# A change to a kernel

A Trainium2 kernel in raw Bass. Each change is traced through the code before it is run; then its result is given, and at the end why.

## The inputs

From the reference program:

~~~python
kernel_name = 'mk_decoder_preln_d2_seqx_r8_58d4a9'
~~~

The reference program's inputs, by name, type and shape:

~~~text
x: float32 [4, 512, 128]
ctx_1024: float32 [4, 32, 128]
fside_BxSxS2_0: float32 [4, 512, 32]
mask_Bx1xS2_ik0: int32 [4, 1, 32]
mask_BxSxS2_ik1: int32 [4, 512, 32]
L0_attn_w_qkv: float32 [128, 384]
L0_attn_wo: float32 [128, 128]
L0_attn_lambda_q1: float32 [8]
L0_attn_lambda_q2: float32 [8]
L0_attn_lambda_k1: float32 [8]
L0_attn_lambda_k2: float32 [8]
L0_attn_norm_w: float32 [16, 8]
L0_ffn_gate_w: float32 [8, 128]
L0_ffn_gate_up_proj: float32 [8, 128, 256]
L0_ffn_down_proj: float32 [8, 128, 128]
L1_attn_Wq: float32 [128, 1024]
L1_attn_Wk: float32 [128, 256]
L1_attn_Wv: float32 [128, 256]
L1_attn_Wo: float32 [1024, 128]
L1_xattn_wq_k: float32 [128, 128]
L1_xattn_wq_b: float32 [128]
L1_xattn_wk_k: float32 [128, 128]
L1_xattn_wk_b: float32 [128]
L1_xattn_wv_k: float32 [128, 128]
L1_xattn_wv_b: float32 [128]
L1_xattn_wo_k: float32 [128, 128]
L1_xattn_wo_b: float32 [128]
L1_ffn_wg_red: float32 [16, 128]
L1_ffn_wg: float32 [8, 16]
L1_ffn_w1: float32 [8, 128, 512]
L1_ffn_b1: float32 [8, 512]
L1_ffn_w2: float32 [8, 512, 128]
L1_ffn_b2: float32 [8, 128]
~~~

## The kernel

This version passes the check below. Parts that the changes do not touch are left out, as marked.

~~~python
from contextlib import ExitStack
import concourse.bass as bass
from concourse import mybir
F32 = mybir.dt.float32
BF16 = mybir.dt.bfloat16
I32 = mybir.dt.int32
ALU = mybir.AluOpType
ACT = mybir.ActivationFunctionType
AX_X = mybir.AxisListType.X
P = 128
B, S, D = 4, 512, 128
SB = S // P
NT = B * SB
KEYS = 32
E = 8
# ... lines 16 to 23 left out
def wait(eng, sem, value):
    if isinstance(value, int) and value <= 0:
        return
    eng.wait_ge(sem, value)
# ... lines 28 to 32 left out
class Scope:
# ... lines 34 to 44 left out
    def sem(self, name):
        self.sems.append(self.nc.alloc_semaphore(f"{self.prefix}_{name}"))
        return self.sems[-1]
    def block(self):
        return self.ctx.enter_context(self.nc.Block())
class Chain:
    def __init__(self, eng, sem):
        self.eng, self.sem, self.n = eng, sem, 0
    def __call__(self, ins):
        self.n += 1
        ins.then_inc(self.sem, 1)
        self.eng.wait_ge(self.sem, self.n)
class LayerNorm:
    EPS = 1e-5
    def __init__(self, sc, g, psum, rows=None, tag="ln", first=0):
# ... lines 60 to 65 left out
        self.stat, self.aggr, self.eps = sc.sem(tag + "_stat"), sc.sem(tag + "_aggr"), sc.sem(tag + "_eps")
        self.rstd_s, self.norm = sc.sem(tag + "_rstd"), sc.sem(tag + "_norm")
        self.turned, self.xt = sc.sem(tag + "_turned"), sc.sem(tag + "_xt")
        self.shift, self.shift_s = sc.sb(tag + "_shift", [P, NT]), sc.sem(tag + "_shift")
        self.shifted = {}
    def vector_stats(self, dve, x_ready=None, batches=range(B)):
        for b in batches:
            if x_ready is not None:
                x_ready(dve, b)
            for n in range(SB * b, SB * b + SB):
                dve.bn_stats(self.stats[:, n, :], self.g.X[:, n, :]).then_inc(self.stat, 1)
# ... lines 77 to 79 left out
    def gpsimd(self, pool, batches=range(B)):
        for b in batches:
            t = slice(SB * b, SB * b + SB)
            pool.wait_ge(self.aggr, SB * (b + 1 - self.first))
            pool.tensor_scalar(self.ve[:, t], self.mv[:, t, 1], self.EPS, None, ALU.add).then_inc(self.eps, 1)
            pool.wait_ge(self.eps, b + 1 - self.first)
            pool.tensor_tensor(self.rstd[:, t], self.ve[:, t], self.g.mhalf[:, 0:SB], ALU.pow).then_inc(self.rstd_s, 1)
    def vector_norm(self, dve, batches=range(B)):
        for b in batches:
            dve.wait_ge(self.rstd_s, b + 1 - self.first)
            for n in range(SB * b, SB * b + SB):
                dve.tensor_scalar(self.rows[:, n, 0:D], self.g.X[:, n, :], self.mv[:, n, 0:1],
                                  self.rstd[:, n:n + 1], ALU.subtract, ALU.mult).then_inc(self.norm, 1)
    def gpsimd_bias(self, pool, batches=range(B)):
        for b in batches:
            t = slice(SB * b, SB * b + SB)
            pool.wait_ge(self.rstd_s, b + 1)
            pool.tensor_tensor(self.shift[:, t], self.mv[:, t, 0], self.rstd[:, t], ALU.mult).then_inc(self.shift_s, 1)
            self.shifted[b] = 2 * len(self.shifted) + 2
            pool.wait_ge(self.shift_s, self.shifted[b] - 1)
            pool.tensor_scalar(self.shift[:, t], self.shift[:, t], -1.0, None, ALU.mult).then_inc(self.shift_s, 1)
    def scalar_norm(self, act, batches=range(B), shifted=None):
        for b in batches:
            act.wait_ge(self.rstd_s, b + 1)
            act.wait_ge(self.shift_s, (shifted or self.shifted)[b])
            for n in range(SB * b, SB * b + SB):
                act.activation(self.rows[:, n, 0:D], self.g.X[:, n, :], ACT.Identity, bias=self.shift[:, n:n + 1],
                               scale=self.rstd[:, n:n + 1]).then_inc(self.norm, 1)
    def tensor(self, pe, batches=range(B)):
        for b in batches:
            pe.wait_ge(self.norm, SB * (b + 1 - self.first))
            wait(pe, self.xt, b + 1 - self.first - len(self.psum))
            for t in range(SB):
                last = pe.transpose(self.psum[b % len(self.psum)][:, t * P:(t + 1) * P], self.rows[:, SB * b + t, 0:D],
                                    self.g.ident[:, :])
            last.then_inc(self.turned, 1)
    def scalar(self, act, batches=range(B)):
        for b in batches:
            act.wait_ge(self.turned, b + 1 - self.first)
            act.activation(self.g.XT[:, b * S:(b + 1) * S], self.psum[b % len(self.psum)][:, :], ACT.Copy
                           ).then_inc(self.xt, 1)
    def vector_copy(self, dve, b):
        dve.wait_ge(self.turned, b + 1)
        dve.tensor_copy(self.g.XT[:, b * S:(b + 1) * S], self.psum[b % len(self.psum)][:, :]).then_inc(self.xt, 1)
    def ready(self, eng, b):
        eng.wait_ge(self.xt, b + 1 - self.first)
FH = 512
FC = FH // P
GD = 16
# ... lines 129 to 145 left out
def stage_front(nc, g, dram):
    with ExitStack() as ctx:
        sc = Scope(nc, ctx, "a0")
# ... lines 149 to 160 left out
        x_in = [sc.sem(f"x_in{b}") for b in range(B)]
        placed = {n: sc.sem("placed_" + n) for n in ("pool", "act", "dve")}
        (w_in, const, tok0, tok1, qkv, s_hi, s_v, s_rest, s_mid, s_lo, small_in, s_small, s_smallc, lam_in, lam, split,
         spread_out) = (
            sc.sem(n) for n in ("w_in", "const", "q_padded", "k_padded", "qkv", "hi_done", "v_done", "rest_done",
# ... lines 166 to 175 left out
        probs = sc.sb("probs", [P, 8, S])
# ... lines 177 to 181 left out
        o_sb = sc.sb("o_sb", [P, S])
# ... lines 183 to 195 left out
        quarter = [rows[0][:, 0, :], rows[0][:, 1, :], rows[1][:, 0, :], rows[1][:, 1, :]]
        own = [quarter[3], quarter[0], quarter[1], quarter[0]]
        y_ps = [quarter[0], quarter[1], quarter[2], quarter[0]]
        ln = LayerNorm(sc, g, own)
        ln2 = LayerNorm(sc, g, own, tag="ln2")
        lp = LayerNorm(sc, g, [quarter[0], turned[2], acc[:, :], turned[2]], tag="lp")
# ... lines 202 to 204 left out
        bias = sc.sb("bias", [P, B, KEYS])
        cw = sc.sb("cw", [P, B, SB, KEYS])
        cmax = sc.sb("cmax", [P, B, SB])
        csum = sc.sb("csum", [P, B, SB])
        cwt = sc.sb("cwt", [P, B, P])
# ... lines 210 to 226 stand in the diff
            "biased", "max", "shifted", "exp", "sum", "cross_recip", "w_turned", "w_copied", "cross_out", "cross_residual"))
        (row_in, row_out, turn_in, turn_out, cut, nm, pv, os_, rl, vgs, comb, pc, vzero) = (
            sc.sem(n) for n in (
                "rows_filled", "rows_read", "turned_filled", "turned_read", "shift_cut", "shift_placed", "pv_done",
                "acc_copied", "recip_done", "v_placed", "combined", "pool_chain", "v_zeroed"))
# ... lines 232 to 238 left out
        def placements(n, which, part, buf):
            tok, slots, col = {"q": (g.q_tok, Q_SLOTS, 0), "k": (g.k_tok, K_SLOTS, D)}[which]
# ... lines 241 to 243 left out
            return [(dst[:, :, :, s0:s0 + step * (count - 1) + 1:step, :], spread(src, 3, count))
                    for s0, count, step in slots[part]]
        def single_placements(n, which, part, buf):
# ... lines 247 to 283 left out
        def _(sp):
# ... lines 285 to 288 left out
            sp.dma_start(wqkv[:, :], dram["L0_attn_w_qkv"]).then_inc(w_in, 16)
            for n, name in enumerate(("L0_attn_lambda_q1", "L0_attn_lambda_k1", "L0_attn_lambda_q2",
                                      "L0_attn_lambda_k2")):
                sp.dma_start(lamv[:, n, :], dram[name].partition_broadcast(P)).then_inc(lam_in, 16)
            for b in range(1, B):
                load_x(b)
            sp.dma_start(ctx_rows[:, :, :], dram["ctx_1024"].rearrange("b k d -> k b d")).then_inc(small_in, 16)
            sp.dma_start(gw[:, :], dram["L0_ffn_gate_w"]).then_inc(small_in, 16)
            for name in g.weights:
                dst, src = g.weights[name]
                sp.dma_start(dst, src).then_inc(g.w_in[name], 16)
            for n in ("wk", "wv", "wq", "wo"):
                sp.dma_start(g.c1[n][:, :], dram[f"L1_xattn_{n}_k"]).then_inc(g.c1_in, 16)
            for n in ("bv", "bo"):
                sp.dma_start(g.c1[n][:, :], dram[f"L1_xattn_w{n[1]}_b"].partition_broadcast(P)).then_inc(g.c1_in, 16)
            for i, n in enumerate(("wq_b", "wk_b")):
                sp.dma_start(g.c1_bqk[:, i:i + 1], dram["L1_xattn_" + n].rearrange("(p a) -> p a", a=1)
                             ).then_inc(g.c1_in, 16)
            for dst, name in ((g.c1_mask, "mask_BxSxS2_ik1"), (g.c1_gp, "fside_BxSxS2_0")):
                sp.dma_start(dst[:, :, :], dram[name].rearrange("b (t p) k -> p (b t) k", p=P)).then_inc(g.c1_in, 16)
            for b in range(B):
                sp.dma_start(nw[:, QUADS * b:QUADS * b + QUADS, :, :].rearrange("p g h d -> p (g h) d"),
                             g.dram["L0_attn_norm_w"].partition_broadcast(P)).then_inc(nw_in, 16)
            sp.dma_start(mask[:, :, :], g.dram["mask_Bx1xS2_ik0"].rearrange("b o k -> (o b) k").partition_broadcast(P)
                         ).then_inc(mask_in, 16)
            sp.wait_ge(zero, 1)
            for t in range(SB):
                sp.dma_start(diag[KEYS * t:KEYS * t + KEYS, :, t, :],
                             g.dram["ctx_1024"].rearrange("b k d -> k b d")).then_inc(diag_in, 16)
            sp.dma_start(wgu[:, :, :], g.dram["L0_ffn_gate_up_proj"].rearrange("e p f -> p e f")).then_inc(m0_in, 16)
            sp.dma_start(wdn[:, :, :], g.dram["L0_ffn_down_proj"].rearrange("e p d -> p e d")).then_inc(m0_in, 16)
            sp.dma_start(g.a1_wv[:, :], g.dram["L1_attn_Wv"]).then_inc(g.a1_wv_in, 16)
            load_heads(sp, g, 0)
            load_heads(sp, g, 1)
            sp.wait_ge(blank_s, 2)
            for n in range(SLOTS1 // BLANK):
# ... lines 325 to 330 stand in the diff
                pe.wait_ge(turn_out, turn_item(i + 1, ("exp", 4 * tb + 3)) + 1 + TURNS0 * r)
                if tb == 0:
                    if i == 0:
                        lp.ready(pe, 2)
# ... lines 335 to 337 left out
                for j in range(4):
                    last = pe.matmul(acc[32 * j:32 * j + 32, :], vg[i % 2][:, tb, j // 2, :],
                                     probs[:, (tb % 2) * 4 + j, :], start=(tb == 0 and i % 2 == 0),
# ... lines 341 to 366 left out
            def turn_tile(i, r, k):
                n = turn_item(i, ("exp", k))
                if k == 0:
                    pe.wait_ge(turn_out, turn_item(i - 1, ("shift", 0)) + 1 + TURNS0 * r)
# ... lines 371 to 396 left out
            def y_of(b):
                pe.wait_ge(g.w_in["wo0"], 16)
                wait(pe, laid, b - 1)
                if b < B - 1:
                    pe.wait_ge(comb, QUADS // 2 * (b + 1))
                else:
                    pe.wait_ge(comb, QUADS // 2 * B - 1)
                    pe.wait_ge(last_done, 1)
                pe.wait_ge(row_out, ALL_ROWS)
                if b == B - 1:
                    pe.wait_ge(rt.shifted, 2)
                for t in range(SB):
                    last = pe.matmul(y_ps[b][:, t * P:(t + 1) * P],
                                     cat[:, b, 2 * t:2 * t + 2, :, :].rearrange("p d g w -> p (d g w)"),
                                     g.wo0[:, :], start=True, stop=True)
                last.then_inc(s_y, 1)
            def rows_turn(b):
                wait(pe, s_res, b)
                ln.tensor(pe, (b,))
            def logits_of(b):
                ln.ready(pe, b)
                for t in range(SB):
                    n = SB * b + t
                    last = pe.matmul(own[b][:, t * KEYS:(t + 1) * KEYS], g.XT[:, n * P:(n + 1) * P],
                                     g.ctx_t[:, KEYS * b:KEYS * b + KEYS], start=True, stop=True)
                last.then_inc(s_lg, 1)
            def cross_turn(b):
                pe.wait_ge(s_e, b + 1)
                pe.transpose(own[b][:, 0:P], cw[:, b].rearrange("p t k -> p (t k)"), g.ident[:, :]).then_inc(s_w, 1)
            def cross_of(b):
                pe.wait_ge(s_wt, b + 1)
                pe.wait_ge(diag_in, 16 * SB)
                pe.matmul(own[b], cwt[:, b, :], diag[:, b].rearrange("p t d -> p (t d)"), start=True, stop=True
# ... lines 430 to 435 stand in the diff
                    ln2.ready(pe, b)
                for n in range(SB * batches[0], SB * batches[-1] + SB):
                    c = (n - SB * batches[0]) * E
                    last = pe.matmul(bank[:, c:c + E], g.XT[:, n * P:(n + 1) * P], g.gwt[:, :], start=True, stop=True)
                last.then_inc(rt.logit_s, 1)
            def gate_up(t):
                b, e, k = t // E, t % E, t % 2
                if e == 0:
# ... lines 444 to 464 stand in the diff
                        turn_tile(i, r, k)
                    if (i, k) == (-1, 13):
                        lp.tensor(pe, (1,))
                    if (i, k) == (0, 3):
                        pe.wait_ge(s_smallc, 2)
                        lp.tensor(pe, (2,))
                    if (i, k) == (0, 7):
                        lp.ready(pe, 1)
                        lp.tensor(pe, (3,))
                    if (i, k) == (0, 14):
                        lp.ready(pe, 3)
                    if k == 11 and i in LATER:
                        later_tile(i, r)
                    if (i, k) in ((N - 1, 11), (N - 1, 14), (N, 1)):
                        y_of(((N - 1, 11), (N - 1, 14), (N, 1)).index((i, k)))
                    if (i, k) in ((N, 8), (N, 13), (N + 1, 1)):
                        rows_turn(((N, 8), (N, 13), (N + 1, 1)).index((i, k)))
                    if (i, k) in ((N, 12), (N, 15), (N + 1, 14)):
                        logits_of(((N, 12), (N, 15), (N + 1, 14)).index((i, k)))
# ... lines 484 to 520 left out
            for n in range(SB):
# ... lines 522 to 525 left out
                pe.matmul(first_bank[n % 2][:, 0:3 * D], g.XT[:, n * P:(n + 1) * P], wqkv[:, :],
                          start=True, stop=True).then_inc(qkv, 1)
            pe.wait_ge(small_in, 32)
            for b in range(B):
                pe.transpose(acc[:, KEYS * b:KEYS * b + KEYS], ctx_rows[:, b, :], g.ident[0:KEYS, 0:KEYS])
            pe.transpose(acc[:, P:P + E], gw[:, :], g.ident[0:E, 0:E]).then_inc(s_small, 1)
# ... lines 532 to 536 left out
            rows_turn2(0)
            pe.wait_ge(m0_in, 32)
            pe.wait_ge(turn_out, ALL_TURNS)
            pe.wait_ge(os_, N // 2)
            for t in range(T):
                gate_up(t)
                if t:
                    down_of(t - 1)
# ... lines 545 to 576 stand in the diff
            v = g.k_tok[:, :, :, :].rearrange("p i t (j w) -> p (i t j) w", w=W0)
            dve.memset(v[:, :, SHIFT:SHIFT + 3], 1.0).then_inc(tok1, 1)
            dve.memset(v[:, :, SHIFT + 3:W0], 0.0).then_inc(tok1, 1)
            lp.vector_stats(dve, lambda e, b: e.wait_ge(x_in[b], 16), (0,))
            lp.vector_norm(dve, (0,))
# ... lines 582 to 627 left out
            def residual(b):
                dve.wait_ge(s_y, b + 1)
                x = g.X[:, SB * b:SB * b + SB, :]
                dve.tensor_tensor(x, x, y_ps[b].rearrange("p (t d) -> p t d", d=D), ALU.add).then_inc(s_res, 1)
                dve.wait_ge(s_res, b + 1)
                ln.vector_stats(dve, None, (b,))
            def soften(b):
                dve.wait_ge(s_lg, b + 1)
                dve.wait_ge(s_bias, 1)
                dve.scalar_tensor_tensor(out=cw[:, b], in0=own[b][:, 0:SB * KEYS].rearrange("p (t k) -> p t k", k=KEYS),
                                         scalar=float(D) ** -0.5, in1=spread(bias[:, b, :], 1, SB), op0=ALU.mult,
                                         op1=ALU.add).then_inc(s_l1, 1)
                dve.wait_ge(s_l1, b + 1)
                dve.tensor_reduce(cmax[:, b, :], cw[:, b], AX_X, ALU.max, negate=True).then_inc(s_nm, 1)
                dve.wait_ge(s_nm, b + 1)
                dve.tensor_tensor(cw[:, b], cw[:, b], spread(cmax[:, b, :], 2, KEYS), ALU.add).then_inc(s_z, 1)
            def cross_sum(b):
                dve.wait_ge(s_e, b + 1)
                dve.reduce_sum(csum[:, b, :], cw[:, b], AX_X).then_inc(s_sum, 1)
                dve.wait_ge(s_sum, b + 1)
                dve.reciprocal(csum[:, b, :], csum[:, b, :]).then_inc(s_r, 1)
            def cross_add(b):
                dve.wait_ge(s_o, b + 1)
                dve.wait_ge(s_r, b + 1)
                for t in range(SB):
                    x = g.X[:, SB * b + t, :]
                    last = dve.scalar_tensor_tensor(out=x, in0=own[b][:, t * D:(t + 1) * D],
                                                    scalar=csum[:, b, t:t + 1], in1=x, op0=ALU.mult, op1=ALU.add)
                last.then_inc(s_x, 1)
            def stats2(b):
                dve.wait_ge(s_x, b + 1)
                ln2.vector_stats(dve, None, (b,))
# ... lines 660 to 688 left out
            def last_pair_tail():
                link = pair_link
                pairs = both[:, :, :, :, :].rearrange("p h t u d -> p (h t u) d")
                dve.wait_ge(last_rt, 1)
                link(dve.tensor_tensor(pairs, pairs, spread(rms[:, :], 2, HD0), ALU.mult))
                for u in range(2):
                    n = N - 2 + u
                    last = dve.tensor_tensor(cat[:, n // QUADS, :, n % QUADS, :].rearrange("p d (h t) -> p h t d", t=SB),
                                             both[:, :, :, u, :], spread(nw[:, n, :, :], 2, SB), ALU.mult)
                last.then_inc(last_done, 1)
            route_link = Chain(dve, rt.chain)
            def hidden(t):
                k = t % 2
                dve.wait_ge(s_si, t + 1)
                dve.wait_ge(s_u, t + 1)
# ... lines 704 to 720 stand in the diff
            ln.vector_copy(dve, 2)
            cross_sum(1)
            ln2.vector_norm(dve, (0,))
            cross_add(1)
            stats2(1)
            soften(2)
            rt.shift(dve, route_link, 0, 0, SB, route_logits(own[0], SB))
            for t in range(T):
                hidden(t)
                if t == 0:
                    rt.softmax(dve, route_link, 0, 0, SB)
                    rt.first(dve, route_link, 0, SB)
                    rt.second(dve, route_link, 0, SB)
                if t == 1:
# ... lines 735 to 793 stand in the diff
                act.wait_ge(s_mid, n + 1)
                for dst, src in single_placements(n, "q", "mid", mid):
                    act.activation(dst, src, ACT.Copy)
                act.wait_ge(s_lo, n + 1)
                for dst, src in single_placements(n, "k", "lo", lo):
                    last = act.activation(dst, src, ACT.Copy)
# ... lines 800 to 803 left out
            for n in range(SB):
                k = n % 2
                act.wait_ge(qkv, n + 1)
                act.activation(g.v_tok[:, 0:QUADS, n, :],
                               first_bank[k][:, 2 * D:3 * D].rearrange("p (g w) -> p g w", g=QUADS), ACT.Copy).then_inc(s_v, 1)
                wait(act, placed["pool"], n - 1)
                wait(act, s_rest, n - 1)
                act.activation(hi[:, k, :], first_bank[k][:, 0:2 * D], ACT.Copy).then_inc(s_hi, 1)
# ... lines 812 to 816 left out
            act.activation(g.ctx_t[:, :], acc[:, 0:P], ACT.Copy).then_inc(s_smallc, 1)
            act.activation(g.gwt[:, :], acc[:, P:P + E], ACT.Copy).then_inc(s_smallc, 1)
            lp.scalar(act, (1, 2, 3))
            def copy_acc(i, r):
                act.wait_ge(pv, 4 * (i - 1) + 4 * SIX * r)
                act.activation(o_sb[:, :], acc[:, :], ACT.Copy).then_inc(os_, 1)
            def body(i, r):
                if has_out(i) and not has_turn(i):
                    copy_acc(i, r)
                for what, k in turn_items(i):
# ... lines 827 to 833 left out
                    if what == "exp":
# ... lines 835 to 837 left out
                        act.activation(probs[:, (tb % 2) * 4 + j, :], turned[n % 3][:, :], ACT.Exp,
                                       scale=float(HD0) ** -0.5).then_inc(turn_out, 1)
# ... lines 840 to 843 left out
                    elif what == "out":
                        wait(act, used, (i - 3) // 2 + SIX // 2 * r)
                        act.activation(o_tok[:, :, :],
                                       turned[n % 3][:, :].rearrange("p (n w) -> p n w", w=32)[:, :, 0:2 * HW],
                                       ACT.Copy).then_inc(turn_out, 1)
                    elif what == "later":
                        t = LATER[i] - SB
                        wait(act, spread_out, t - 1)
                        act.activation(later[t % 2][:, :], turned[n % 3][:, 0:3 * D], ACT.Copy).then_inc(turn_out, 1)
                    else:
                        act.activation(q2[i % 2][:, :], turned16[n % 3][:, 0:S], ACT.Copy).then_inc(turn_out, 1)
# ... lines 855 to 857 left out
            def cross_copy(b):
                act.wait_ge(s_w, b + 1)
                act.activation(cwt[:, b, :], own[b][:, 0:P], ACT.Copy).then_inc(s_wt, 1)
            def silu_of(t):
                k = t % 2
# ... lines 863 to 907 stand in the diff
            pool.memset(g.ident[:, :], 0.0).then_inc(const, 1)
            pool.wait_ge(const, 2)
            pool.affine_select(out=g.ident[:, :], in_=g.ident[:, :], compare_op=ALU.not_equal, fill=1.0, base=0,
                               pattern=[[-1, P]], channel_multiplier=1).then_inc(const, 1)
            pool.wait_ge(const, 3)
            pool.tensor_copy(g.ident16[:, :], g.ident[:, :]).then_inc(const, 1)
            pool.iota(g.rank[:, :], pattern=[[-1, E]], base=E, channel_multiplier=0,
                      allow_small_or_imprecise_dtypes=True).then_inc(const, 1)
            v = g.q_tok[:, :, :, :].rearrange("p i t (j w) -> p (i t j) w", w=W0)
# ... lines 917 to 921 left out
            pool.memset(blank[:, :, :], 0.0).then_inc(blank_s, 1)
            pool.wait_ge(blank_s, 1)
            pool.memset(blank[:, :, D], float(NT * P)).then_inc(blank_s, 1)
# ... lines 925 to 968 left out
            def body(i, r):
                if has_row(i):
# ... lines 971 to 979 left out
                    pool.tensor_copy(qs[u][:, :, :], g.q_tok[:, i + SIX * r, :, :]).then_inc(cut, 1)
# ... lines 981 to 1019 left out
                if has_norm(i) and i < N + 2:
# ... lines 1021 to 1039 left out
                    for u in range(2):
                        n = 2 * m + u + SIX * r
                        dst = cat[:, n // QUADS, :, n % QUADS, :] if isinstance(n, int) else by_unit[:, n, :, :]
                        last = pool.tensor_tensor(dst.rearrange("p d (h t) -> p h t d", t=SB),
                                                  both[:, :, :, u, :], spread(nw[:, n, :, :], 2, SB), ALU.mult)
# ... lines 1045 to 1072 stand in the diff
        self.p = sc.sb("rt_p", [P, NT, E])
        self.t = sc.sb("rt_t", [P, NT, E])
        self.pick = [sc.sb(f"rt_pick{i}", [P, NT, E]) for i in range(2)]
        self.v = sc.sb("rt_v", [P, NT])
        self.score = sc.sb("rt_score", [P, NT])
        self.route = sc.sb("route", [P, E, NT])
        self.logit_s, self.shifted, self.exp, self.chain, self.done = (
            sc.sem(n) for n in ("rt_logits", "rt_shifted", "rt_exp", "rt_chain", "rt_done"))
    def scalar(self, act, group, n0, n1):
        act.wait_ge(self.shifted, group + 1)
        act.activation(self.p[:, n0:n1, :], self.p[:, n0:n1, :], ACT.Exp).then_inc(self.exp, 1)
    def shift(self, dve, link, group, n0, n1, logits):
        p, v = self.p[:, n0:n1, :], self.v[:, n0:n1]
        dve.wait_ge(self.logit_s, group + 1)
        link(dve.tensor_reduce(v, logits, AX_X, ALU.max, negate=True))
        dve.tensor_tensor(p, logits, spread(v, 2, E), ALU.add).then_inc(self.shifted, 1)
# ... lines 1089 to 1107 left out
    def weigh(self, dve, link, n0, n1, eps):
# ... lines 1109 to 1112 left out
        for last in (False, True):
# ... lines 1114 to 1118 left out
        dve.tensor_tensor(self.route[:, :, n0:n1].rearrange("p e n -> p n e"), p, spread(v, 2, E), ALU.mult
                          ).then_inc(self.done, 1)
# ... lines 1121 to 1136 left out
def stage_attention1(nc, g):
    with ExitStack() as ctx:
        sc = Scope(nc, ctx, "a1")
# ... lines 1140 to 1143 left out
        ln = LayerNorm(sc, g, turn, first=B - 1)
# ... lines 1145 to 1160 left out
        copied = [sc.sem(f"turn_copied{j}") for j in range(2)]
        (wo_in, cz, v_mm, v_ev, vcp, pj, pje, s_s, mx, ex, ri, scl, tps, pvs, cte, ys, ye) = (
            sc.sem(n) for n in (
                "wo_in", "causal_ready", "v_projected", "v_copied", "v_placed", "projected", "proj_copied",
                "scores", "max", "exp", "recip", "divided", "turned", "pv", "context_copied", "y", "residual"))
        small_in, hm = sc.sem("small_in"), sc.sem("constants")
# ... lines 1167 to 1190 left out
        def _(sp):
# ... lines 1192 to 1203 left out
            def body(i, r):
                if i + 2 < N:
                    sp.wait_ge(pj, projection(i, 2) + 1 + ALL_PJ * r)
# ... lines 1207 to 1252 left out
        def _(pe):
# ... lines 1254 to 1309 left out
            def y_of(i, r):
                pe.wait_ge(cte, PAIRS * (i + 1) + ALL_PV * r)
                for sb in range(SB):
                    for p in range(PAIRS):
                        w = wo[:, GROUP * both(i) + quarter_of(i, p), :]
                        last = pe.matmul(misc[:, sb * P:(sb + 1) * P], ct[p][:, sb * P:(sb + 1) * P], w,
                                         start=(p == 0), stop=(p == PAIRS - 1))
                last.then_inc(ys, 1)
# ... lines 1318 to 1346 left out
        def _(act):
            act.activation(warm[:, :], g.mhalf[:, 0:1], ACT.Exp)
            def copy_projection(i, r, which):
                act.wait_ge(pj, projection(i, which) + 1 + ALL_PJ * r)
                if which == 0:
                    act.activation(k_s[i // 2 % 2][:, :], misc[:, :], ACT.Copy, scale=float(HD1) ** -0.5).then_inc(pje, 1)
                else:
                    act.activation(q_s[i % 2][which - 1][:, :], misc[:, :], ACT.Copy).then_inc(pje, 1)
            copy_projection(0, 0, 0)
            copy_projection(0, 0, 1)
            for n in range(NT):
# ... lines 1358 to 1360 left out
                act.activation(vals[:, HKV * (n // SB):HKV * (n // SB) + HKV, n % SB, :],
                               score[n // 2 % 2][:, n % 2, 0:HKV * HD1].rearrange("p (h d) -> p h d", h=HKV),
                               ACT.Copy).then_inc(v_ev, 1)
# ... lines 1364 to 1370 left out
            def copy_turn(i, r, it, j):
# ... lines 1372 to 1374 left out
                act.activation(pt[p][j][:, 0:sb + 1, sb * P:(sb + 1) * P],
                               turn[j][:, 0:(sb + 1) * P].rearrange("p (a s) -> p a s", s=P),
                               ACT.Copy).then_inc(copied[j], 1)
            def copy_context(i, r, p):
                act.wait_ge(pvs, PAIRS * i + p + 1 + ALL_PV * r)
                wait(act, ys, i + TURN * r)
                act.activation(ct[p][:, :], acc[:, :], ACT.Copy).then_inc(cte, 1)
# ... lines 1382 to 1447 left out
def stage_cross1_mixture1(nc, g, out):
    with ExitStack() as ctx:
        sc = Scope(nc, ctx, "c1")
# ... lines 1451 to 1455 left out
        ln = LayerNorm(sc, g, [proj, proj])
# ... lines 1457 to 1468 left out
        on = [sc.sb(f"on{i}", [P, SB, D]) for i in range(2)]
        ot = [sc.sb(f"ot{i}", [P, S]) for i in range(2)]
        (hm, vz, s_bias, c4, s_kt, s_ktc, s_kd, s_v, s_vd, s_q, s_qc, s_lg, s_l1, s_nm, s_z, s_e, s_sum,
         s_r, s_w, s_wt, s_wtc, s_o, s_on, s_ot, s_otc, s_y, s_x, s_xb) = (sc.sem(n) for n in (
# ... lines 1473 to 1477 left out
        ln2 = LayerNorm(sc, g, [proj], rows=xe, tag="lm")
# ... lines 1479 to 1482 left out
        up = [bank.rearrange("p (f q) -> p f q", q=P) for bank in flat[2:4]]
        xps = [flat[4], flat[5]]
        down = [tail[:, :], proj[:, :]]
# ... lines 1486 to 1488 left out
        wgu = sc.sb("wgu", [E, GD])
# ... lines 1490 to 1517 left out
        hid = [sc.sb(f"hid{i}", [P, FC, P]) for i in range(2)]
# ... lines 1519 to 1522 left out
        xs_in = [sc.sem(f"xs_in{t}") for t in range(TILES1)]
        back = [sc.sem(f"back{b}") for b in range(B)]
        y_out = [sc.sem(f"y_out{i}") for i in range(4)]
        (prep, wn, wnd, prep_c, r_logit, r_shift, r_exp, s_pick, s_rank, chain, s_pos, s_rts, s_rtt, s_rttc, s_bo, s_bx,
         s_map, s_b1, scat, s_id, s_xp, s_xc, s_w1, s_up, s_h, s_dn, s_ys, s_fin, stored) = (sc.sem(n) for n in (
# ... lines 1528 to 1531 left out
        s_b2, s_res = sc.sem("bias_row"), sc.sem("residual_row")
        T = TILES1
# ... lines 1534 to 1542 left out
        def _(sp):
            sp.wait_ge(s_map, 2)
            sp.wait_ge(scat, 16 * NT)
            for t in range(T):
                first = sp.value_load(row_i[0:1, t:t + 1], min_val=0, max_val=SLOTS1 - P)
                sp.dma_start(xs[:, t, :], xs_d[bass.ds(first, P), :]).then_inc(xs_in[t], 16)
            for i in range(4):
                sp.wait_ge(y_out[i], 16 * len(range(i, T, 4)))
        @block.gpsimd
        def _(pool):
# ... lines 1553 to 1566 left out
            for step in range(STEPS):
# ... lines 1568 to 1581 left out
                if step % SB == 2 and step // SB < B:
                    b = step // SB
                    pool.wait_ge(ln.norm, SB * (b + 1))
# ... lines 1585 to 1611 left out
        def _(pe):
# ... lines 1613 to 1615 left out
            def project(b):
                ln.ready(pe, b)
                pe.matmul(proj[:, :], g.c1["wq"][:, :], g.XT[:, b * S:(b + 1) * S], start=True, stop=True).then_inc(s_q, 1)
            def logits_of(s):
                b, t = batch(s), s % SB
                if t == 0:
                    pe.wait_ge(s_qc, b + 1)
                    pe.wait_ge(s_kd, b + 1)
                wait(pe, s_l1, s - 1)
                pe.matmul(logits[s % 2][:, :, :].rearrange("p h k -> p (h k)"), qt[:, b, t * P:(t + 1) * P],
                          kd[:, b].rearrange("p h k -> p (h k)"), start=True, stop=True).then_inc(s_lg, 1)
            def route_logits(b):
                pe.wait_ge(s_l1, NT if b else NT - 1)
                wait(pe, s_pos, b - 1)
                ln2.ready(pe, b)
                for k in range(SB):
                    n = SB * b + k
                    last = pe.matmul(gate_ps[b][:, k * E:(k + 1) * E], g.XT[:, n * P:(n + 1) * P], wge[:, :],
                                     start=True, stop=True)
                last.then_inc(r_logit, 1)
            def rank_of(p):
                pe.wait_ge(s_pick, p + 1)
                n0, w = PASSES[p][0], width(p)
                pe.matmul(rank_ps[p][:, 0:w, :], g.m1_below[:, :], pick16[:, span(p), :], start=True, stop=False,
                          skip_group_check=True)
# ... lines 1641 to 1654 left out
            pe.transpose(tail[:, 0:E * FC], g.m1_b1r[:, :], g.ident[0:E * FC, 0:E * FC]).then_inc(prep, 1)
            pe.transpose(tail[0:GD, P:P + E], wgu[:, :], g.ident[0:E, 0:E]).then_inc(prep, 1)
# ... lines 1657 to 1660 left out
            for step in range(STEPS):
# ... lines 1662 to 1689 left out
                if closes(s):
                    b = batch(s)
                    pe.wait_ge(s_on, b + 1)
                    wait(pe, s_x, b)
# ... lines 1694 to 1722 left out
            def turn_of(t):
                pe.wait_ge(xs_in[t], 16)
                wait(pe, s_xc, t - 1)
                pe.transpose(xps[t % 2][:, 0:P], xs[:, t, 0:D], g.ident[:, :]).then_inc(s_xp, 1)
            def up_of(t):
                pe.wait_ge(s_w1, t + 1)
                pe.wait_ge(s_xc, t + 1)
                wait(pe, s_h, FC * (t - 1))
# ... lines 1731 to 1734 left out
            def down_of(t):
                wait(pe, s_ys, t - 1)
                e = pe.value_load(eid_i[0:1, t:t + 1], min_val=0, max_val=E - 1)
                for f in range(FC):
                    pe.wait_ge(s_h, FC * t + f + 1)
# ... lines 1740 to 1742 left out
                last.then_inc(s_dn, 1)
# ... lines 1744 to 1754 left out
        def _(act):
# ... lines 1756 to 1758 left out
            def keep_rows(b):
                act.wait_ge(s_x, b + 1)
                act.activation(xe[:, SB * b:SB * b + SB, RES1:ROW1], g.X[:, SB * b:SB * b + SB, :], ACT.Copy).then_inc(s_res, 1)
# ... lines 1762 to 1771 left out
            act.activation(b1t[:, :, :].rearrange("p e f -> p (e f)"), tail[:, 0:E * FC], ACT.Copy).then_inc(prep_c, 1)
            act.activation(wgut[:, :], tail[0:GD, P:P + E], ACT.Copy).then_inc(prep_c, 1)
            copy_q(0)
            act.wait_ge(prep, 3)
            act.activation(wge[:, :], tail[:, 2 * P:2 * P + E], ACT.Copy).then_inc(prep_c, 1)
            for step in range(STEPS):
# ... lines 1778 to 1782 left out
                if has(s):
                    act.wait_ge(s_wt, s + 1)
                    wait(act, s_o, s - 1)
                    act.activation(wt[s % 2][:, :, :], turn[s % 2][:, :, :], ACT.Copy).then_inc(s_wtc, 1)
# ... lines 1787 to 1791 left out
                if closes(s):
# ... lines 1793 to 1795 left out
                    act.activation(ot[b % 2][:, :], tail[:, :], ACT.Copy).then_inc(s_otc, 1)
# ... lines 1797 to 1821 left out
            for t in range(T):
                wait(act, s_dn, t - 1)
                act.wait_ge(s_up, t + 1)
                for f in range(FC):
                    act.activation(hid[t % 2][:, f, :], up[t % 2][:, f, :], ACT.Gelu, bias=b1s[:, t, f:f + 1]
                                   ).then_inc(s_h, 1)
        @block.vector
        def _(dve):
# ... lines 1830 to 1844 left out
            dve.tensor_scalar(wgu[:, :], wg_n[:, :], wnorm[:, 3:4], None, ALU.mult).then_inc(wnd, 1)
# ... lines 1846 to 1889 left out
            for step in range(STEPS):
# ... lines 1891 to 1920 left out
                if closes(s):
# ... lines 1922 to 1925 left out
                    dve.tensor_tensor(x, x, tail[:, :].rearrange("p (t d) -> p t d", d=D), ALU.add).then_inc(s_x, 1)
                    dve.wait_ge(s_x, b + 1)
# ... lines 1928 to 2008 left out
        sc = Scope(nc, ctx, "g")
        g = Globals()
        g.dram = dram
        g.X = sc.sb("X", [P, NT, D])
        g.XN = sc.sb("XN", [P, NT, D])
        g.XT = sc.sb("XT", [P, B * S])
        g.ident = sc.sb("ident", [P, P])
# ... lines 2016 to 2040 left out
                g.q_tok = s1.sb("q_tok", [P, UNITS, SB, 4 * W0], BF16)
# ... lines 2042 to 2073 left out
~~~

## The check

Each version is built for the chip and then run in the instruction-level simulator with its race detector on. The run must end, and the outputs must be finite and agree with the reference within bounds. A version can fail by a data race, a semaphore race, a deadlock, NaN or inf, wrong values, a read of memory that it has not written, or a refusal by the build. The simulator fills memory that was never written with NaN and refuses most reads of bytes that still belong to an earlier tile.

## Change 1, to the kernel above

~~~diff
--- before.py
+++ after.py
@@ -210,17 +210,24 @@
         rt = Router(sc, g)
         lq = LayerNorm(sc, g, [quarter[1]], tag="lq")
         T = E * B
-        BY_POOL = 0
         wgu = sc.sb("wgu", [P, E, 2 * D])
         wdn = sc.sb("wdn", [P, E, D])
         gate, up = [acc, turned[2]], [turned[1], turned[0]]
         down = [quarter[3].rearrange("p (t d) -> p t d", d=D), quarter[2].rearrange("p (t d) -> p t d", d=D)]
         silu, hid = [probs[:, i, :] for i in range(2)], [probs[:, 2 + i, :] for i in range(2)]
-        part = [probs[:, 4 + i, :].rearrange("p (t d) -> p t d", d=D) for i in range(2)]
+        routed = [probs[:, 4 + i, :] for i in range(3)]
+        share = g.q_tok[:, :, :, :].rearrange("p i t w -> p (i t w)").bitcast(F32).rearrange(
+            "p (n e s) -> p n e s", n=2, e=E)
+        share_rows = o_sb[0:E, :]
+        share_d = nc.dram_tensor("route_rows", (B, E, S), F32).ap()
+        share_bank = {1: quarter[1], 2: quarter[1], 3: quarter[0]}
         blank = sc.sb("blank", [P, 1, ROW1])
-        m0_in, s_g, s_u, s_si, s_h, s_dn, s_cp, s_ad, s_dx, blank_s, blank_d = (
-            sc.sem(n) for n in ("expert_weights_in", "gate", "up", "silu", "hidden", "down", "down_scaled", "down_added",
-                                "down_residual", "blank_set", "slots_blank"))
+        m0_in, s_g, s_u, s_si, s_h, s_dn, s_dx, blank_s, blank_d = (
+            sc.sem(n) for n in ("expert_weights_in", "gate", "up", "silu", "hidden", "down", "down_residual", "blank_set",
+                                "slots_blank"))
+        share_turned, share_copied, share_out, s_xr = (
+            sc.sem(n) for n in ("share_turned", "share_copied", "share_out", "routed_rows"))
+        share_in = {b: sc.sem(f"share_in{b}") for b in range(1, B)}
         (lastc, last_ms, last_rt, last_done, nw_in, nws, used, laid, zero, diag_in, mask_in, s_bias, s_y, s_res, s_lg, s_l1, s_nm, s_z, s_e, s_sum, s_r, s_w, s_wt,
          s_o, s_x) = (sc.sem(n) for n in (
             "last_chain", "last_squares", "last_root", "last_placed", "nw_in", "nw_scaled", "o_used", "laid_out", "diag_zero", "diag_in", "mask_in", "bias", "projected", "residual", "logits",
@@ -325,6 +332,14 @@
                 sp.dma_start(g.m1_xs_d[n * BLANK:(n + 1) * BLANK, :].rearrange("(p a) d -> p a d", p=P),
                              blank[:, :, :].broadcast_to([P, BLANK // P, ROW1])).then_inc(blank_d, 16)
             sp.wait_ge(blank_d, 16 * (SLOTS1 // BLANK))
+            for b in range(1, B):
+                sp.wait_ge(share_copied, b)
+                sp.dma_start(share_d[b], share_rows).then_inc(share_out, 16)
+                sp.wait_ge(share_out, 16 * b)
+                wait(sp, s_xr, E * (b - 2))
+                for e in range(0, E, 2):
+                    sp.dma_start(share[:, b % 2, e:e + 2, :], share_d[b, e:e + 2].partition_broadcast(P)
+                                 ).then_inc(share_in[b], 16)
         @block.tensor
         def _(pe):
             def pv_group(i, r, tb):
@@ -430,6 +445,8 @@
                           ).then_inc(s_o, 1)
             def rows_turn2(b):
                 pe.wait_ge(s_l1, b + 1)
+                if b == 2:
+                    pe.wait_ge(share_copied, 1)
                 ln2.tensor(pe, (b,))
             def route_of(group, batches, bank):
                 for b in batches:
@@ -444,21 +461,33 @@
                     ln2.ready(pe, b)
                 wait(pe, s_h, t - 1)
                 pe.matmul(gate[k][:, :], wgu[:, e, 0:D], g.XT[:, b * S:(b + 1) * S], start=True, stop=True).then_inc(s_g, 1)
-                pe.matmul(up[k][:, :], wgu[:, e, D:2 * D], g.XT[:, b * S:(b + 1) * S], start=True, stop=True).then_inc(s_u, 1)
+                if b:
+                    pe.wait_ge(s_xr, t - E + 1)
+                rows_of = routed[t % 3] if b else g.XT[:, 0:S]
+                pe.matmul(up[k][:, :], wgu[:, e, D:2 * D], rows_of, start=True, stop=True).then_inc(s_u, 1)
             def down_of(t):
-                e, k = t % E, t % 2
+                b, e = t // E, t % E
+                k = t % 2 if b == 0 else (b + 1) % 2
                 if t == 0:
                     pe.wait_ge(rt.shifted, 1)
                 if t == 1:
                     pe.wait_ge(s_res, 3)
                 pe.wait_ge(s_h, t + 1)
-                if t - 2 < BY_POOL:
-                    wait(pe, s_cp, t - 1)
-                else:
-                    wait(pe, s_dx, t - 1 - BY_POOL)
+                if b == 0:
+                    wait(pe, s_dx, t - 1)
+                elif e == 0:
+                    pe.wait_ge(s_dx, (E - 1, E, E + 1)[b - 1])
                 for i in range(SB):
-                    last = pe.matmul(down[k][:, i, :], hid[k][:, i * P:(i + 1) * P], wdn[:, e, :], start=True, stop=True)
+                    last = pe.matmul(down[k][:, i, :], hid[t % 2][:, i * P:(i + 1) * P], wdn[:, e, :],
+                                     start=(b == 0 or e == i == 0), stop=(b == 0 or e == E - 1), skip_group_check=b > 0)
                 last.then_inc(s_dn, 1)
+            def share_turn(b):
+                pe.wait_ge(rt.done, b + 1)
+                if b == 1:
+                    pe.wait_ge(s_x, 3)
+                for t in range(SB):
+                    last = pe.transpose(share_bank[b][0:E, t * P:(t + 1) * P], rt.route[:, :, SB * b + t], g.ident[:, :])
+                last.then_inc(share_turned, 1)
             def body(i, r):
                 for k in range(16):
                     if has_turn(i):
@@ -545,32 +574,38 @@
                 if t == 0:
                     route_of(0, (0,), own[0])
                     cross_turn(2)
+                if t == 1:
+                    cross_of(2)
                 if t == 2:
                     rows_turn2(1)
                 if t == 3:
                     route_of(1, (1,), own[1])
                 if t == 5:
-                    cross_of(2)
+                    y_of(3)
+                if t == 6:
+                    share_turn(1)
+                if t == 7:
+                    rows_turn2(2)
                 if t == 8:
-                    y_of(3)
-                if t == 10:
-                    rows_turn2(2)
+                    route_of(2, (2,), own[2])
+                    rows_turn(3)
+                if t == 9:
+                    logits_of(3)
                 if t == 11:
-                    route_of(2, (2,), own[2])
+                    cross_turn(3)
                 if t == 12:
-                    rows_turn(3)
+                    cross_of(3)
                 if t == 13:
-                    logits_of(3)
-                if t == 15:
-                    cross_turn(3)
+                    share_turn(2)
                 if t == 16:
-                    cross_of(3)
-                if t == 20:
                     rows_turn2(3)
+                if t == 17:
+                    route_of(3, (3,), own[3])
+                    pe.wait_ge(share_copied, 2)
                 if t == 21:
-                    route_of(3, (3,), own[3])
-                if t in (15, 23, 30):
-                    lq.tensor(pe, ((15, 23, 30).index(t),))
+                    share_turn(3)
+                if t in (17, 23, 30):
+                    lq.tensor(pe, ((17, 23, 30).index(t),))
             down_of(T - 1)
         @block.vector
         def _(dve):
@@ -704,17 +739,18 @@
                 wait(dve, s_dn, t - 1)
                 dve.tensor_tensor(hid[k], silu[k], up[k][:, :], ALU.mult).then_inc(s_h, 1)
             def add(t):
-                b, e, k = t // E, t % E, t % 2
-                if e == 0:
-                    dve.wait_ge(rt.done, b + 1)
+                dve.wait_ge(rt.done, 1)
                 dve.wait_ge(s_dn, t + 1)
-                wait(dve, s_dx, t - BY_POOL)
+                wait(dve, s_dx, t)
                 for i in range(SB):
-                    n = SB * b + i
-                    x = g.X[:, n, :]
-                    last = dve.scalar_tensor_tensor(out=x, in0=down[k][:, i, :], scalar=rt.route[:, e, n:n + 1],
+                    x = g.X[:, i, :]
+                    last = dve.scalar_tensor_tensor(out=x, in0=down[t % 2][:, i, :], scalar=rt.route[:, t, i:i + 1],
                                                     in1=x, op0=ALU.mult, op1=ALU.add)
                 last.then_inc(s_dx, 1)
+            def add_batch(b):
+                dve.wait_ge(s_dn, E * (b + 1))
+                x = g.X[:, SB * b:SB * b + SB, :]
+                dve.tensor_tensor(x, x, down[(b + 1) % 2], ALU.add).then_inc(s_dx, 1)
             def route_logits(bank, n):
                 return bank[:, 0:n * E].rearrange("p (n e) -> p n e", e=E)
             run(dve, body)
@@ -735,59 +771,61 @@
                     rt.weigh(dve, route_link, 0, SB, 1e-9)
                     ln2.vector_norm(dve, (1,))
                 if t == 2:
+                    cross_sum(2)
                     last_pair_head()
+                if t == 3:
+                    rt.shift(dve, route_link, 1, SB, 2 * SB, route_logits(own[1], SB))
+                    cross_add(2)
+                    stats2(2)
                 if t == 4:
-                    rt.shift(dve, route_link, 1, SB, 2 * SB, route_logits(own[1], SB))
-                    cross_sum(2)
-                if t == 5:
                     rt.softmax(dve, route_link, 1, SB, 2 * SB)
                     rt.first(dve, route_link, SB, 2 * SB)
-                if t == 6:
+                    last_pair_tail()
+                if t == 5:
                     rt.second(dve, route_link, SB, 2 * SB)
                     rt.weigh(dve, route_link, SB, 2 * SB, 1e-9)
+                    ln2.vector_norm(dve, (2,))
+                if t == 6:
+                    residual(3)
                 if t == 7:
-                    last_pair_tail()
-                    cross_add(2)
-                    stats2(2)
-                if t == 8:
-                    residual(3)
+                    ln.vector_norm(dve, (3,))
                 if t == 9:
-                    ln2.vector_norm(dve, (2,))
+                    rt.shift(dve, route_link, 2, 2 * SB, 3 * SB, route_logits(own[2], SB))
                 if t == 10:
-                    ln.vector_norm(dve, (3,))
+                    soften(3)
                 if t == 11:
-                    rt.shift(dve, route_link, 2, 2 * SB, 3 * SB, route_logits(own[2], SB))
-                if t == 13:
-                    soften(3)
-                if t == 15:
                     rt.softmax(dve, route_link, 2, 2 * SB, 3 * SB)
                     rt.first(dve, route_link, 2 * SB, 3 * SB)
-                    cross_sum(3)
-                if t == 16:
+                if t == 12:
                     rt.second(dve, route_link, 2 * SB, 3 * SB)
                     rt.weigh(dve, route_link, 2 * SB, 3 * SB, 1e-9)
-                if t == 17:
+                if t == 13:
+                    cross_sum(3)
                     cross_add(3)
                     stats2(3)
+                if t == 15:
+                    ln2.vector_norm(dve, (3,))
+                if t == 17:
+                    add_batch(1)
+                if t == 18:
+                    rt.shift(dve, route_link, 3, 3 * SB, NT, route_logits(own[3], SB))
                 if t == 19:
-                    ln2.vector_norm(dve, (3,))
-                if t == 21:
-                    rt.shift(dve, route_link, 3, 3 * SB, NT, route_logits(own[3], SB))
-                if t == 23:
                     rt.softmax(dve, route_link, 3, 3 * SB, NT)
                     rt.first(dve, route_link, 3 * SB, NT)
-                if t == 24:
+                if t == 20:
                     rt.second(dve, route_link, 3 * SB, NT)
                     rt.weigh(dve, route_link, 3 * SB, NT, 1e-9)
-                if t in (12, 20, 27):
-                    b = (12, 20, 27).index(t)
-                    dve.wait_ge(s_ad if E * (b + 1) <= BY_POOL else s_dx, E * (b + 1))
+                if t == 25:
+                    add_batch(2)
+                if t in (14, 21, 26):
+                    b = (14, 21, 26).index(t)
+                    dve.wait_ge(s_dx, E + b)
                     lq.vector_stats(dve, None, (b,))
-                if t in (14, 22, 29):
-                    lq.vector_norm(dve, ((14, 22, 29).index(t),))
-                if t - 1 >= BY_POOL:
+                if t in (16, 22, 28):
+                    lq.vector_norm(dve, ((16, 22, 28).index(t),))
+                if 0 <= t - 1 < E:
                     add(t - 1)
-            add(T - 1)
+            add_batch(3)
         @block.scalar
         def _(act):
             def place_mid(n):
@@ -863,45 +901,43 @@
                 act.wait_ge(s_g, t + 1)
                 wait(act, s_h, t - 1)
                 act.activation(silu[k], gate[k][:, :], ACT.Silu).then_inc(s_si, 1)
-            def scale_down(t):
-                b, e, k = t // E, t % E, t % 2
-                if e == 0:
-                    act.wait_ge(rt.done, b + 1)
-                act.wait_ge(s_dn, t + 1)
-                wait(act, s_ad, t - 1)
-                for i in range(SB):
-                    n = SB * b + i
-                    last = act.activation(part[k][:, i, :], down[k][:, i, :], ACT.Copy, scale=rt.route[:, e, n:n + 1])
-                last.then_inc(s_cp, 1)
+            def share_copy(b):
+                act.wait_ge(share_turned, b)
+                wait(act, share_out, 16 * (b - 1))
+                act.activation(share_rows, share_bank[b][0:E, :], ACT.Copy).then_inc(share_copied, 1)
             run(act, body)
             ln2.scalar(act, (0,))
             cross_exp(2)
             rt.scalar(act, 0, 0, SB)
             for t in range(T):
                 silu_of(t)
-                if 0 <= t - 1 < BY_POOL:
-                    scale_down(t - 1)
                 if t == 0:
                     cross_copy(2)
                 if t == 2:
                     ln2.scalar(act, (1,))
-                if t == 4:
+                if t == 3:
                     rt.scalar(act, 1, SB, 2 * SB)
+                if t == 6:
+                    share_copy(1)
+                if t == 7:
+                    ln2.scalar(act, (2,))
+                if t == 8:
+                    ln.scalar(act, (3,))
                 if t == 10:
-                    ln2.scalar(act, (2,))
-                if t == 12:
-                    ln.scalar(act, (3,))
-                if t == 14:
                     rt.scalar(act, 2, 2 * SB, 3 * SB)
                     cross_exp(3)
-                if t == 15:
+                if t == 11:
                     cross_copy(3)
-                if t == 20:
+                if t == 13:
+                    share_copy(2)
+                if t == 16:
                     ln2.scalar(act, (3,))
-                if t == 22:
+                if t == 18:
                     rt.scalar(act, 3, 3 * SB, NT)
-                if t in (15, 23, 30):
-                    lq.scalar(act, ((15, 23, 30).index(t),))
+                if t == 21:
+                    share_copy(3)
+                if t in (17, 23, 30):
+                    lq.scalar(act, ((17, 23, 30).index(t),))
         @block.gpsimd
         def _(pool):
             pool.memset(g.mhalf[:, :], -0.5).then_inc(const, 1)
@@ -1045,28 +1081,30 @@
                     last.then_inc(comb, 1)
                 if i == N:
                     lay_out(3)
-            def add(t):
-                b, k = t // E, t % 2
-                pool.wait_ge(s_cp, t + 1)
-                wait(pool, s_ad, t)
-                x = g.X[:, SB * b:SB * b + SB, :]
-                pool.tensor_tensor(x, x, part[k], ALU.add).then_inc(s_ad, 1)
+            def route_rows(t):
+                b, e = t // E, t % E
+                if e == 0:
+                    ln2.ready(pool, b)
+                pool.wait_ge(share_in[b], 16 * (e // 2 + 1))
+                wait(pool, s_u, t - 2 if t >= E + 3 else 0)
+                pool.tensor_tensor(routed[t % 3], g.XT[:, b * S:(b + 1) * S], share[:, b % 2, e, :], ALU.mult
+                                   ).then_inc(s_xr, 1)
             run(pool, body)
             ln2.gpsimd(pool, (0, 1))
             for t in range(T):
+                if E <= t + 2 < T:
+                    route_rows(t + 2)
                 if t == 2:
                     pool.wait_ge(last_ms, 1)
                     pool.tensor_tensor(rms[:, :], ms[:, :], g.mhalf[:, 0:4 * SB], ALU.pow).then_inc(last_rt, 1)
+                if t == 3:
+                    ln2.gpsimd(pool, (2,))
                 if t == 6:
-                    ln2.gpsimd(pool, (2,))
-                if t == 7:
                     ln.gpsimd(pool, (3,))
-                if t == 16:
+                if t == 13:
                     ln2.gpsimd(pool, (3,))
-                if t in (11, 19, 26):
-                    lq.gpsimd(pool, ((11, 19, 26).index(t),))
-                if t < BY_POOL:
-                    add(t)
+                if t in (14, 21, 26):
+                    lq.gpsimd(pool, ((14, 21, 26).index(t),))
 class Router:
     def __init__(self, sc, g):
         self.g = g
~~~

### Trace

1. Hunks in order.
 - Declarations: `BY_POOL` and `part` go. `routed` is `probs[:, 4..6]`, `share` is a fp32 view of `g.q_tok`, `share_rows` is `o_sb[0:8]`. `share_d` is DRAM. `share_bank` uses quarters 1, 1, 0. `s_cp`, `s_ad` go. `share_turned`, `share_copied`, `share_out`, `s_xr`, `share_in[1..3]` come.
 - SP: a loop over b = 1..3 that stores the weights and broadcasts them back.
 - PE: `rows_turn2(2)` gains a wait; `up` reads `routed`; `down_of` accumulates a batch in one bank; `share_turn`; new timetable.
 - DVE: `add` serves batch 0 only; `add_batch`; new timetable.
 - ACT: `share_copy` replaces `scale_down`; new timetable.
 - Pool: `route_rows` replaces `add`; new timetable.

2. Space and shape. `share` needs 2 x 8 x 512 fp32, 32 KiB per partition. `g.q_tok` is `[P, UNITS, SB, 4 * W0]` BF16; `UNITS` and `W0` are in left-out lines, so the equality cannot be formed. No SBUF tensor is added, so there is no growth. Pool touches only SBUF in `route_rows` (`routed`, `g.XT`, `share`), and SP reads `o_sb` in SBUF, never PSUM.

3. Does `down_of` accumulate correctly with four column groups in one bank? For t=8, k = (1+1)%2 = 0, quarter 3. `start` holds only at e=0, i=0. The Trainium skill's PSUM page says that this flag clears the bits of the whole bank for the written quadrants, so i=1..3 find their bits clear and overwrite. At e=1..7 all four add. Batch 2 (t=16) uses quarter 2, batch 3 (t=24) quarter 3.

4. Are those banks free? At t=8 `s_dx` must be 7, which is `add(6)`, the last reader of quarter 3. At t=16 it must be 8, `add(7)` on quarter 2. At t=24 it must be 9, which is `add_batch(1)`. The increments come in that order from DVE, `add(7)` at loop 8 and `add_batch(1)` at loop 17. These waits close the bank reuse.

5. Quarter 1 passes from `cross_add(2)` to `share_turn(1)`: `s_x` >= 3 closes it. Then `rows_turn2(2)` waits `share_copied` >= 1. `share_turn(2)` waits `rt.done` >= 3, after the logits in own[2] were read. `lq.tensor(0)` at t=17 follows `share_copied` >= 2. Quarter 0: `y_of(3)` waits `rt.shifted` >= 2; `share_turn(3)` waits `rt.done` >= 4, after own[3] was read. Bank hand-overs hold.

6. Can the new timetable deadlock? Pool loop 6 calls `route_rows(8)`: it needs `share_in[1]`, hence ACT `share_copy(1)` at 6, hence PE `share_turn(1)` at 6, hence `rt.done` 2 from DVE loop 5 and `s_x` 3 from DVE loop 3. DVE loop 5 also needs `ln2.gpsimd(2)` from Pool loop 3. All lie earlier. `y_of(3)` at PE 5 needs `last_done` from DVE 4, which needs `last_rt` from Pool 2. `ln.gpsimd(3)` comes after `route_rows(8)` on Pool 6 and feeds DVE 7. PE 11 needs `cross_exp(3)`, ACT 10, from DVE 10. Pool 14 needs `share_turn(2)`, PE 13, from DVE 12; Pool 22 needs PE 21 from DVE 20. No cycle appears.

7. `routed` slots. `route_rows(11)` writes slot 2, last read by `up` of t=8; the wait is `s_u` >= 9. For t=31 it is `s_u` >= 29, up of t=28, slot 1, and 31%3 is 1. PE waits `s_xr` >= t-7, so t=8 takes 1. Closed by these two waits.

8. `o_sb` and `share` reuse. `share_copy(2)` waits `share_out` >= 16, so the first store has read the rows. SP waits `share_out` >= 16b before reading `share_d[b]` back, with one store in flight at a time. For b=3, slot 1 is rewritten after `s_xr` >= 8, when Pool has finished batch 1. Those orders hold.

9. What does each broadcast's semaphore prove? SP issues, with no wait between them,
 `for e in range(0, E, 2):` `sp.dma_start(share[:, b % 2, e:e + 2, :], ...).then_inc(share_in[b], 16)`.
 For b=1 that is four DMAs (e = 0, 2, 4, 6), all incrementing `share_in[1]`, total 64. Pool runs `pool.wait_ge(share_in[b], 16 * (e // 2 + 1))`: t=8, 9 wait for 16; t=10, 11 for 32; t=12, 13 for 48; t=14, 15 for 64.

10. Can the wait for 16 be met by something other than the first DMA? The skill's DMA page says the engines used by a DMA finish independently and each posts its own +1; when two DMAs in flight share one semaphore, a wait for 16(k+1) can pass before DMA k has landed, since the later one's early completions fill the count. It also says completion is not FIFO per issuing engine. So 16 can be, for example, 12 from e=0 and 4 from e=2. Pool would then read `share[:, 1, 0, :]` with some partitions not yet written.

11. Does any other line order it? Between the four DMAs SP has no wait on `share_in[b]`, and `s_xr` guards only a whole slot across batches. Pool's preceding `ln2.ready` concerns XT. Only the wait for 64 is a full total. Loads printed elsewhere, such as those waited for by totals (`small_in` 32, `scat` 16 * NT) or with a semaphore each (`x_in[b]`, `xs_in[t]`), keep their waits unambiguous. The same partial waits recur for b=2 and b=3.

12. `add_batch(b)` reads X after `s_dn` >= 8(b+1); `stats2(b)` had waited for `s_x` on DVE. `lq` of batch b waits `s_dx` >= 8+b: 8, 9, 10, correct values.

13. Weighing: arithmetic, banks and schedule hold as far as printed. The intermediate waits on `share_in[b]` with four DMAs outstanding are met by different sets of increments, on every schedule in which all four are issued together. The forecast is a report of a semaphore race at `route_rows(8)`; a data race on `share` is the same fault seen from the memory side.

Verdict before the run: it fails with a semaphore race (chance of passing: 14 in 100).

### Result

The version failed with a semaphore race.

~~~text
SemaphoreRace: Pool (I-7977) waits for semaphore $180 a0_share_in1 >= 16, which can be met by SP (I-106) (incremented it to 16) and also by SP (I-109) (incremented it to 64): on hardware the wait may pass after either.
~~~

## Trying a fix

Steps 9 to 11 already found this fault. Semaphore $180 is `share_in[1]`; the waiter I-7977 is Pool's first wait for 16 in `route_rows`. SP's I-106 and I-109 are the first and fourth broadcasts. Batches 2 and 3 share the slip; waiting for the full total cures all three.

~~~diff
--- before.py
+++ after.py
@@ -1086,5 +1086,5 @@
                 if e == 0:
                     ln2.ready(pool, b)
-                pool.wait_ge(share_in[b], 16 * (e // 2 + 1))
+                pool.wait_ge(share_in[b], 16 * (E // 2))
                 wait(pool, s_u, t - 2 if t >= E + 3 else 0)
                 pool.tensor_tensor(routed[t % 3], g.XT[:, b * S:(b + 1) * S], share[:, b % 2, e, :], ALU.mult
~~~

Each `share_in[b]` receives exactly four increments of 16, so a wait for 64 needs all of them and proves all eight rows. No semaphore or space is added. SP issues the four broadcasts without waiting on Pool between them, so no cycle appears; batch 3 needs only `s_xr` at 8. The remaining risk is a second fault hidden so far, such as in the `g.q_tok` view or the accumulation in one bank. Chance of passing: 80 in 100.

The patched version passed the check.

The run confirms that the full total removes the report; the patched version was not run on a chip. The patch cures the fault but over-orders: `routed` for e = 0 now also waits for the rows of e = 6, giving up the overlap of Pool's first products with the later broadcasts. The forecast's "batch 3 needs only `s_xr` at 8" holds only of what SP needs from Pool: SP also waits for `share_copied` at 3 and `share_out` at 48.

## Why change 1 failed

The deciding rule is on the Trainium skill's DMA page: the engines of one DMA finish independently, completion is not FIFO per issuing engine, and two DMAs in flight on one semaphore can fill a count before the first has landed. Before the change no broadcast was needed: DVE read `rt.route` in SBUF after `rt.done`. On a chip, Pool could multiply by rows of `share` not yet landed, so harm is possible by the skill page; not run.

The trace in hindsight. The forecast of the trace was right, by the right cause; steps 9 to 11 decided it.

Step 6 is false in "All lie earlier": `route_rows(8)` in Pool's loop 6 needs PE's `share_turn(1)` and ACT's `share_copy(1)`, both in loop 6 as well. The acyclic finding itself stands.

The patched version settles the doubt about the `share` view of `g.q_tok`, whose size step 2 left open: it builds with the view unchanged. It also ran to the end, with the timetable and the bank hand-overs accepted in the simulator. The remark in step 13 on a data race is not shown by the runs.

To carry over. When one transfer is split into several DMAs issued without a wait between them, check that no consumer waits for a partial count on a semaphore they share; each needs its own semaphore, or the wait must be for the full total, or the later DMAs must be issued only after the counted ones have completed or after the consumer's wait has passed.
